# A change to a kernel

A Trainium2 kernel in raw Bass. Each change is traced through the code before it is run; then its result is given, and at the end why.

## The inputs

The reference program's inputs, by name, type and shape:

~~~text
x: float32 [32, 32, 256]
cond_2048: float32 [32, 256]
L0_cond_coupling: float32 [256, 256]
L0_cond_bias: float32 [256]
L0_ffn_router_w: float32 [256, 32]
L0_ffn_w_gate: float32 [32, 256, 96]
L0_ffn_w_up: float32 [32, 256, 96]
L0_ffn_w_down: float32 [32, 96, 256]
L0_ffn_ws_gate: float32 [256, 512]
L0_ffn_ws_up: float32 [256, 512]
L0_ffn_ws_down: float32 [512, 256]
~~~

## The kernel

This version passes the check below.

~~~python
import concourse.bass as bass
from concourse import mybir
from contextlib import ExitStack
F32 = mybir.dt.float32
F16 = mybir.dt.float16
ALU = mybir.AluOpType
ACT = mybir.ActivationFunctionType
P = 128
B, T, H = 32, 32, 256
E, I, SI, TOPK = 32, 96, 512, 4
NH = H // P
SPC = P // B
NC = T // SPC
SW = NH * B
GT = 4
GC = GT * P
NG = (E * I + SI) // GC
NGR = E * I // GC
UW = 8 * I
NU = E // 8 + 1
GATE, UP, DOWN = range(3)
ORDER = [(0, GATE), (0, UP), (1, GATE), (1, UP), (2, GATE), (2, UP), (3, GATE), (3, UP), (0, DOWN),
         (4, GATE), (4, UP), (1, DOWN), (2, DOWN), (3, DOWN), (4, DOWN)]
HID = NG * GC
STG = 4 * SPC
WARM = 3
DT, EPS, ALPHA, BETA, CLAMP = 0.01, 0.08, 0.7, 0.8, 20.0
CQ = [DT / 2, DT / 2, DT, DT / 6]
CP = [v * EPS for v in CQ]
PSHIFT = ALPHA / BETA
WSCALE = 16.0
CSCALE = 1.0 / WSCALE / 16.0
LOW = -1.0e30
HIGH = 1.0e30
def build(nc, x, cond, coupling, bias, router_w, w_gate, w_up, w_down, ws_gate, ws_up, ws_down, out):
    ctx = ExitStack()
    with ctx:
        def sb(name, shape, dt=F32):
            return ctx.enter_context(nc.sbuf_tensor(name, shape, dt))
        def pb(name, shape, dt=F32):
            return ctx.enter_context(nc.psum_tensor(name, shape, dt))
        def sem(name):
            return ctx.enter_context(nc.semaphore(name))
        x_tok = sb("x_tok", [P, NC, H])
        drive = sb("drive", [P, NC, NH, SPC, B])
        drive_now = sb("drive_now", [P, NH, SPC, B])
        bias_row = sb("bias_row", [NH, P])
        bias_dt = sb("bias_dt", [P, NH])
        cond_row = sb("cond_row", [B, H])
        coup_row = sb("coup_row", [P, NH, H])
        coup_hi = sb("coup_hi", [P, NH, H], F16)
        coup_lo = sb("coup_lo", [P, NH, H], F16)
        router = sb("router", [P, NH, E])
        identf = sb("identf", [P, P])
        ident16 = sb("ident16", [P, P], F16)
        q_new = sb("q_new", [P, NH, SPC, B])
        q_raw = sb("q_raw", [P, NH, B])
        q_hi = sb("q_hi", [P, NH, SPC, B], F16)
        q_lo = sb("q_lo", [P, NH, SPC, B], F16)
        tok_hi = sb("tok_hi", [P, NH, SPC * B], F16)
        tok_lo = sb("tok_lo", [P, NH, SPC * B], F16)
        y = sb("y", [P, 3, NH, B])
        th = sb("th", [P, NH, B])
        th_hi = sb("th_hi", [P, NH, B], F16)
        th_lo = sb("th_lo", [P, NH, B], F16)
        sq = sb("sq", [P, NH, B])
        cubic = sb("cubic", [P, NH, B])
        base = sb("base", [P, NH, B])
        qdp = sb("qdp", [P, 4, NH, B])
        qd_half = sb("qd_half", [P, NH, B])
        qd_full = sb("qd_full", [P, NH, B])
        dq = sb("dq", [P, 3, NH, B])
        dsum = sb("dsum", [P, 5, NH, B])
        slope = sb("slope", [P, NH, B])
        pk = sb("pk", [P, 4, NH, B])
        psum = sb("psum", [P, 4, NH, B])
        p_three = sb("p_three", [P, NH, B])
        p_clip = sb("p_clip", [P, NH, B])
        stage_g = sb("stage_g", [P, 2, NH, UW])
        stage_u = sb("stage_u", [P, 2, NH, UW])
        stage_d = sb("stage_d", [P, 2, UW // P, H])
        wg_hi = sb("wg_hi", [P, NH, HID], F16)
        wg_lo = sb("wg_lo", [P, NH, HID], F16)
        wu_hi = sb("wu_hi", [P, NH, HID], F16)
        wu_lo = sb("wu_lo", [P, NH, HID], F16)
        wd = sb("wd", [P, HID // P, 2, H], F16)
        silu = sb("silu", [P, 4, GC])
        hid = sb("hid", [P, NG, GC])
        hid_hi = sb("hid_hi", [P, NG, GC], F16)
        hid_lo = sb("hid_lo", [P, NG, GC], F16)
        hidT = sb("hidT", [P, NG, 2 * GT, P], F16)
        logit = sb("logit", [P, E + TOPK])
        top8 = sb("top8", [P, 8])
        half_max = sb("half_max", [P, 1])
        tz = sb("tz", [P, E])
        ez_den = sb("ez_den", [P, E])
        ez_rec = sb("ez_rec", [P, E])
        ez = sb("ez", [P, E])
        marked = sb("marked", [P, E + TOPK])
        ez_top = sb("ez_top", [P, E])
        ez_sum = sb("ez_sum", [P, 1])
        ez_inv = sb("ez_inv", [P, 1])
        comb = sb("comb", [P, E])
        part = sb("part", [P, H])
        primer = sb("primer", [P, 1])
        ps_gate = [pb(f"ps_gate{i}", [P, GC]) for i in range(2)]
        ps_up = [pb(f"ps_up{i}", [P, GC]) for i in range(3)]
        ps_hidT = pb("ps_hidT", [P, 2 * GT, P], F16)
        ps_out = pb("ps_out", [P, 2 * H])
        ps_scan = pb("ps_scan", [P, GC])
        ps_logit = ps_scan[:, SW:SW + E]
        ps_coupled = ps_scan[:, 0:SW].rearrange("p (n b) -> p n b", n=NH)
        cond_in, bias_in, coup_in, router_in = sem("cond_in"), sem("bias_in"), sem("coup_in"), sem("router_in")
        x0_in, x_in = sem("x0_in"), sem("x_in")
        w_in = [[sem(f"w{kind}_in{u}") for kind in "gud"] for u in range(NU)]
        zeroed, ident_ok, consts_ok, primed = sem("zeroed"), sem("ident_ok"), sem("consts_ok"), sem("primed")
        coup_mm, coup_hi_ok, coup_lo_ok, cond_mm, bias_mm = (
            sem("coup_mm"), sem("coup_hi_ok"), sem("coup_lo_ok"), sem("cond_mm"), sem("bias_mm"))
        bias_ok, xT_mm, drive_ok = sem("bias_ok"), sem("xT_mm"), sem("drive_ok")
        drive_now_ok = sem("drive_now_ok")
        w_hi_ok, w_lo_ok = sem("w_hi_ok"), sem("w_lo_ok")
        y_ok, pk_ok, coupled = sem("y_ok"), sem("pk_ok"), sem("coupled")
        th_hi_ok, th_ok, th_lo_ok = sem("th_hi_ok"), sem("th_ok"), sem("th_lo_ok")
        sq_ok, qd_ok, dq_ok, dsum_ok, dsum4_ok = (
            sem("sq_ok"), sem("qd_ok"), sem("dq_ok"), sem("dsum_ok"), sem("dsum4_ok"))
        qdp_pool, qdp_ok = sem("qdp_pool"), sem("qdp_ok")
        psum_ok, p_three_ok, p_clip_ok, p0_ok = sem("psum_ok"), sem("p_three_ok"), sem("p_clip_ok"), sem("p0_ok")
        slope_ok, cubic_ok, base_ok, raw_ok = (
            sem("slope_ok"), sem("cubic_ok"), sem("base_ok"), sem("raw_ok"))
        qhi_ok, qlo_ok, tok_ok = sem("qhi_ok"), sem("qlo_ok"), sem("tok_ok")
        gate_mm, up_mm, hidT_mm, down_mm = sem("gate_mm"), sem("up_mm"), sem("hidT_mm"), sem("down_mm")
        silu_ok, hid_ok, hhi_ok, hlo_ok, hidT_ok = (
            sem("silu_ok"), sem("hid_ok"), sem("hhi_ok"), sem("hlo_ok"), sem("hidT_ok"))
        logit_mm, logit_ok, half_ok, tz_ok = sem("logit_mm"), sem("logit_ok"), sem("half_ok"), sem("tz_ok")
        route_step = sem("route_step")
        part_ok, res_ok, out_sent = sem("part_ok"), sem("res_ok"), sem("out_sent")
        def up_bank(g):
            return ps_up[g % 2 if g < NG - 1 else 2]
        def silu_slot(g):
            return silu[:, g % 3 if g < NG - 1 else 3, :]
        def first(c):
            return isinstance(c, int) and c == 0
        def arg(s, k):
            return q_new[:, :, (s - 1) % SPC, :] if k == 0 else y[:, k - 1, :, :]
        def split_count(u, kind):
            return NH * (ORDER.index((u, kind)) + 1)
        def split_for_group(g):
            return max(split_count(u, UP) for u in range(min(NU - 1, ((g + 1) * GC - 1) // UW) + 1))
        def split_for_tile(t):
            u = min(NU - 1, t * P // UW)
            tiles = (UW if u < NU - 1 else SI) // P
            return split_count(u, DOWN) - (1 if t - u * UW // P < tiles // NH else 0)
        def weight_piece(u, kind, n):
            width = UW if u < NU - 1 else SI
            if kind != DOWN:
                cols = slice(u * UW, u * UW + width)
                hi, lo = ((wg_hi, wg_lo), (wu_hi, wu_lo))[kind]
                return (stage_g, stage_u)[kind][:, u % 2, n, 0:width], hi[:, n, cols], lo[:, n, cols]
            half = width // P // NH
            tiles = slice(u * UW // P + n * half, u * UW // P + (n + 1) * half)
            return stage_d[:, u % 2, n * half:(n + 1) * half, :], wd[:, tiles, 0, :], wd[:, tiles, 1, :]
        HIGH_AT = [1, 2, 4, 5, 6, 8, 10, 11, 13, 14]
        HIGH_AT += [STG + i for i in (0, 1, 2, 3, 4, 5, 8, 9, 10, 11, 12, 13, 14, 15)]
        HIGH_AT += [2 * STG + i for i in (1, 3, 4, 6, 8, 9)]
        LOW_AT = [2, 3, 5, 6, 7, 9, 11, 13, 14, 15]
        LOW_AT += [STG + i for i in (1, 2, 3, 5, 6, 7, 9, 10, 12, 12, 13, 14)]
        LOW_AT += [2 * STG + i for i in (0, 1, 3, 4, 5, 7, 9, 10)]
        def pieces_at(at, c):
            return [[n for n, stage in enumerate(at) if stage == c * STG + i] for i in range(STG)]
        HIGH_PIECES = [pieces_at(HIGH_AT, c) for c in range(3)]
        LOW_PIECES = [pieces_at(LOW_AT, c) for c in range(3)]
        NO_PIECES = [[]] * STG
        def ps_xT(c, n):
            bank = (ps_gate[1], ps_up[0], ps_up[1], ps_out)[c % 4]
            return bank[:, n * P:(n + 1) * P]
        TURN_LAG, DOWN_LAG = 4, 6
        BLOCK = 3 * H * GT + 2 * 3 * NH * GC + 2 * GT * P
        STEP_ENDS = [0.24, 0.48, 0.73, 1.0]
        ENDS = [(s + end) / SPC for s in range(SPC) for end in STEP_ENDS]
        def slot_at(b, columns):
            at = (b * BLOCK + columns) / (NG * BLOCK)
            return int(at) * STG + sum(at % 1 >= end for end in ENDS)
        MATRIX = [[] for _ in range(2 * STG)]
        for b in range(NG + DOWN_LAG):
            cols = 0
            for i in range(GT):
                if b >= DOWN_LAG:
                    MATRIX[slot_at(b, cols)].append(("down", b - DOWN_LAG, i))
                cols += 3 * H
            for i in range(3 * NH):
                if b < NG:
                    MATRIX[slot_at(b, cols)].append(("gate", b, i))
                cols += GC
            if TURN_LAG <= b < NG + TURN_LAG:
                MATRIX[slot_at(b, cols)].append(("turn", b - TURN_LAG, 0))
            cols += 2 * GT * P
            for i in range(3 * NH):
                if b < NG:
                    MATRIX[slot_at(b, cols)].append(("up", b, i))
                cols += GC
        def after(kind, g):
            return max(i for i, units in enumerate(MATRIX) if any(u[:2] == (kind, g) for u in units)) + 1
        def segments(g):
            out, unit, end = [], g * GC, (g + 1) * GC
            while unit < end:
                e = unit // I
                stop = min(end, (e + 1) * I if e < E else unit + GC // 4)
                out.append((e if e < E else None, unit - g * GC, stop - g * GC))
                unit = stop
            return out
        ROUTE_PICK, ROUTE_WEIGHTS = 2, 3
        VECTOR, SCALAR = ([[] for _ in range(2 * STG)] for _ in range(2))
        vector_load, scalar_load = [0] * STG, [0] * STG
        vector_load[ROUTE_PICK] = vector_load[ROUTE_WEIGHTS] = 400
        VECTOR_ROOM, SCALAR_ROOM = 1180, 1060
        def place(table, load, room, item, columns, slot):
            while load[slot % STG] + columns > room:
                slot += 1
            load[slot % STG] += columns
            table[slot].append(item)
            return slot
        at = after("down", NG - 1)
        for j in range(2):
            at = place(VECTOR, vector_load, VECTOR_ROOM, ("finish", 0, j), H + 60, at)
        for g in range(NG):
            at = place(SCALAR, scalar_load, SCALAR_ROOM if g < NG - 1 else 2 * SCALAR_ROOM, ("silu", g, 0), GC,
                       min(after("gate", g), STG - 1))
            at = max(at, after("up", g) + 1)
            for j, (_, a, b) in enumerate(segments(g)):
                at = place(VECTOR, vector_load, VECTOR_ROOM, ("product", g, j), b - a + 100, at)
            at = place(SCALAR, scalar_load, SCALAR_ROOM, ("high", g, 0), GC, at + 1)
            for j in range(2):
                at = place(VECTOR, vector_load, VECTOR_ROOM, ("low", g, j), GC // 2 + 60, at + 1 - j)
            assert at <= after("turn", g) - 1
            at = after("turn", g)
            for j in range(2):
                at = place(SCALAR, scalar_load, SCALAR_ROOM, ("turned", g, j), GC, at)
        block = ctx.enter_context(nc.Block())
        @block.sync
        def _(sp):
            steps = x.rearrange("b (c s) h -> s b c h", s=SPC)
            sp.dma_start(cond_row[:, :], cond).then_inc(cond_in, 16)
            sp.dma_start(coup_row[:, :, :], coupling.rearrange("(n p) k -> p n k", p=P)).then_inc(coup_in, 16)
            sp.dma_start(bias_row[:, :], bias.rearrange("(n p) -> n p", p=P)).then_inc(bias_in, 16)
            for s in range(SPC):
                sp.dma_start(x_tok[s * B:(s + 1) * B, 0, :], steps[s, :, 0, :]).then_inc(x0_in, 16)
            for n, (u, kind) in enumerate(ORDER):
                if n == 3:
                    for s in range(SPC):
                        sp.dma_start(x_tok[s * B:(s + 1) * B, 1:NC, :], steps[s, :, 1:NC, :]).then_inc(x_in, 16)
                    sp.dma_start(router[:, :, :], router_w.rearrange("(n p) e -> p n e", p=P)).then_inc(router_in, 16)
                if u >= 2:
                    sp.wait_ge(w_hi_ok, split_count(u - 2, kind))
                    sp.wait_ge(w_lo_ok, split_count(u - 2, kind))
                routed = u < NU - 1
                if kind == DOWN:
                    wd_rows = w_down.rearrange("e i h -> (e i) h")[u * UW:(u + 1) * UW, :] if routed else ws_down
                    sp.dma_start(stage_d[:, u % 2, 0:wd_rows.shape[0] // P, :],
                                 wd_rows.rearrange("(t p) h -> p t h", p=P)).then_inc(w_in[u][kind], 16)
                    continue
                dst, w, ws = ((stage_g, w_gate, ws_gate), (stage_u, w_up, ws_up))[kind]
                for half in range(NH):
                    rows = slice(half * P, (half + 1) * P)
                    if routed:
                        sp.dma_start(dst[:, u % 2, half, :].rearrange("p (e i) -> p e i", i=I),
                                     w[8 * u:8 * u + 8, rows, :].rearrange("e p i -> p e i"))\
                            .then_inc(w_in[u][kind], 16)
                    else:
                        sp.dma_start(dst[:, u % 2, half, 0:SI], ws[rows, :]).then_inc(w_in[u][kind], 16)
            outs = out.rearrange("b (c s) h -> c s b h", s=SPC)
            for c in range(NC):
                sp.wait_ge(res_ok, c + 1)
                for s in range(SPC):
                    sp.dma_start(outs[c, s], x_tok[s * B:(s + 1) * B, c, :]).then_inc(out_sent, 16)
            sp.wait_ge(out_sent, 16 * NC * SPC)
        @block.gpsimd
        def _(pool):
            nc.gpsimd.memset(identf[:, :], 0.0).then_inc(zeroed, 1)
            nc.gpsimd.memset(ident16[:, :], 0.0).then_inc(zeroed, 1)
            pool.wait_ge(zeroed, 2)
            pool.wait_ge(primed, 1)
            for m in (identf, ident16):
                nc.gpsimd.affine_select(out=m[:, :], in_=m[:, :], compare_op=ALU.not_equal, fill=1.0, base=0,
                                        pattern=[[-1, P]], channel_multiplier=1).then_inc(ident_ok, 1)
            def sums(c, s, k):
                n, done = c * STG + 4 * s + k, c * SPC + s
                add, sub = ALU.add, ALU.subtract
                tt = nc.gpsimd.tensor_tensor
                q, d = arg(s, 0), drive_now[:, :, s, :]
                def tanh_low():
                    pool.wait_ge(th_ok, n + 1)
                    tt(th_lo[:, :, :], th[:, :, :], th_hi[:, :, :], sub).then_inc(th_lo_ok, 1)
                pool.wait_ge(y_ok, n + 1)
                if k == 0:
                    if s == 0:
                        if first(c):
                            pool.wait_ge(drive_ok, NH)
                        else:
                            pool.wait_ge(drive_now_ok, c)
                    tt(qd_half[:, :, :], q, d, add).then_inc(qd_ok, 1)
                    tanh_low()
                    pool.wait_ge(qd_ok, 2 * done + 1)
                    tt(qd_full[:, :, :], qd_half[:, :, :], d, add).then_inc(qd_ok, 1)
                    pool.wait_ge(p0_ok, done + 1)
                    tt(qdp[:, 0, :, :], qd_half[:, :, :], pk[:, 0, :, :], sub).then_inc(qdp_pool, 1)
                    return
                if k == 1:
                    pool.wait_ge(pk_ok, 3 * done + 1)
                    tt(qdp[:, 1, :, :], qd_half[:, :, :], pk[:, 1, :, :], sub).then_inc(qdp_pool, 1)
                    tanh_low()
                    tt(dq[:, 0, :, :], arg(s, k), q, sub).then_inc(dq_ok, 1)
                    pool.wait_ge(dq_ok, 3 * done + 1)
                    tt(dsum[:, 0, :, :], dq[:, 0, :, :], d, add).then_inc(dsum_ok, 1)
                    return
                if k == 2:
                    tt(dq[:, 1, :, :], arg(s, k), q, sub).then_inc(dq_ok, 1)
                    tanh_low()
                    pool.wait_ge(dq_ok, 3 * done + 2)
                    pool.wait_ge(dsum_ok, 4 * done + 1)
                    tt(dsum[:, 1, :, :], dsum[:, 0, :, :], dq[:, 1, :, :], add).then_inc(dsum_ok, 1)
                    pool.wait_ge(dsum_ok, 4 * done + 2)
                    tt(dsum[:, 2, :, :], dsum[:, 1, :, :], dq[:, 1, :, :], add).then_inc(dsum_ok, 1)
                    pool.wait_ge(pk_ok, 3 * (done + 1))
                    pool.wait_ge(dsum_ok, 4 * done + 3)
                    tt(dsum[:, 3, :, :], dsum[:, 2, :, :], pk[:, 3, :, :], sub).then_inc(dsum_ok, 1)
                    tt(psum[:, 0, :, :], pk[:, 1, :, :], pk[:, 2, :, :], add).then_inc(psum_ok, 1)
                    return
                tanh_low()
                for i in range(3):
                    pool.wait_ge(psum_ok, 4 * done + i + 1)
                    tt(psum[:, i + 1, :, :], psum[:, i, :, :], pk[:, (2, 3, 0)[i], :, :], (add, add, sub)[i])\
                        .then_inc(psum_ok, 1)
            def q_low(c, s):
                n = c * SPC + s + 1
                pool.wait_ge(y_ok, 4 * n + 1)
                pool.wait_ge(qhi_ok, n)
                if s == 0 and not first(c):
                    pool.wait_ge(tok_ok, 2 * c)
                nc.gpsimd.tensor_tensor(q_lo[:, :, s, :], q_new[:, :, s, :], q_hi[:, :, s, :], ALU.subtract)\
                    .then_inc(qlo_ok, 1)
            def chunk(c):
                for s in range(SPC):
                    for k in range(4):
                        sums(c, s, k)
                        if k == 0 and s > 0:
                            q_low(c, s - 1)
                q_low(c, SPC - 1)
            nc.gpsimd.memset(logit[:, :], LOW).then_inc(consts_ok, 1)
            nc.gpsimd.memset(drive[:, NC - 1, :, :, :], 0.0).then_inc(consts_ok, 1)
            chunk(0)
            with pool.Fori(1, NC) as c:
                chunk(c)
        @block.scalar
        def _(act):
            act.wait_ge(zeroed, 2)
            nc.scalar.activation(primer[:, :], identf[:, 0:1], ACT.Silu).then_inc(primed, 1)
            act.wait_ge(coup_mm, 1)
            nc.scalar.activation(coup_hi[:, :, :], ps_gate[0][:, :].rearrange("p (n m) -> p n m", n=NH), ACT.Copy,
                                 scale=WSCALE).then_inc(coup_hi_ok, 1)
            act.wait_ge(bias_mm, 1)
            nc.scalar.activation(bias_dt[:, :], ps_up[2][:, 0:NH], ACT.Copy, scale=DT / 2, bias=-PSHIFT * DT / 2)\
                .then_inc(bias_ok, 1)
            act.wait_ge(bias_ok, 1)
            def drive_of(c):
                act.wait_ge(xT_mm, c + 1)
                for n in range(NH):
                    to = drive_now[:, n, :, :] if c == 0 else drive[:, c - 1, n, :, :]
                    nc.scalar.activation(to, ps_xT(c, n).rearrange("p (s b) -> p s b", b=B),
                                         ACT.Identity, scale=DT / 2, bias=bias_dt[:, n:n + 1]).then_inc(drive_ok, 1)
            def tanh(c, s, k):
                act.wait_ge(y_ok, c * STG + 4 * s + k + 1)
                nc.scalar.activation(th_hi[:, :, :], arg(s, k), ACT.Tanh).then_inc(th_hi_ok, 1)
                nc.scalar.activation(th[:, :, :], arg(s, k), ACT.Tanh).then_inc(th_ok, 1)
                nc.scalar.activation(sq[:, :, :], arg(s, k), ACT.Square).then_inc(sq_ok, 1)
            def new_p(c, s):
                act.wait_ge(p_clip_ok, c * SPC + s)
                nc.scalar.activation(pk[:, 0, :, :], p_clip[:, :, :], ACT.Copy, scale=1 / 3).then_inc(p0_ok, 1)
            def q_high(c, s):
                act.wait_ge(y_ok, 4 * (c * SPC + s + 1) + 1)
                if s == 0 and not first(c):
                    act.wait_ge(tok_ok, 2 * c)
                nc.scalar.activation(q_hi[:, :, s, :], q_new[:, :, s, :], ACT.Copy).then_inc(qhi_ok, 1)
            def split_high(piece):
                (u, kind), n = ORDER[piece // NH], piece % NH
                if n == 0:
                    act.wait_ge(w_in[u][kind], 16 if kind == DOWN else 16 * NH)
                src, hi, _ = weight_piece(u, kind, n)
                nc.scalar.activation(hi, src, ACT.Copy, scale=WSCALE).then_inc(w_hi_ok, 1)
            def silu_of(f, g):
                act.wait_ge(gate_mm, NG * f + g + 1)
                if 3 <= g < NG - 1:
                    act.wait_ge(hid_ok, NG * f + g - 2)
                elif g < 3 and not first(f):
                    act.wait_ge(hid_ok, NG * f + g - 3)
                nc.scalar.activation(silu_slot(g), ps_gate[g % 2][:, :], ACT.Silu, scale=1 / WSCALE)\
                    .then_inc(silu_ok, 1)
            def hidden_high(f, g):
                act.wait_ge(hid_ok, NG * f + g + 1)
                nc.scalar.activation(hid_hi[:, g, :], hid[:, g, :], ACT.Copy).then_inc(hhi_ok, 1)
            def hidden_turned(f, g, j):
                act.wait_ge(hidT_mm, NG * f + g + 1)
                half = slice(j * GT, (j + 1) * GT)
                nc.scalar.activation(hidT[:, g, half, :], ps_hidT[:, half, :], ACT.Copy).then_inc(hidT_ok, 1)
            def route_tanh(f):
                act.wait_ge(half_ok, f + 1)
                nc.scalar.activation(tz[:, :], logit[:, 0:E], ACT.Tanh, scale=0.5, bias=half_max[:, 0:1])\
                    .then_inc(tz_ok, 1)
            def ffn_work(f, items):
                for kind, g, j in items:
                    if kind == "silu":
                        silu_of(f, g)
                    elif kind == "high":
                        hidden_high(f, g)
                    else:
                        hidden_turned(f, g, j)
            def chunk(c, scan, ffn, pieces, before=True):
                for i in range(STG):
                    s, k = i // 4, i % 4
                    if scan:
                        tanh(c, s, k)
                        if k == 0 and not (first(c) and s == 0):
                            new_p(c, s)
                        if k == 0 and s > 0:
                            q_high(c, s - 1)
                    if ffn and i == ROUTE_PICK:
                        route_tanh(c - 1)
                    for piece in pieces[i]:
                        split_high(piece)
                    if scan and not ffn and i > STG - NC:
                        drive_of(i - (STG - NC))
                    if ffn and before:
                        ffn_work(c - 2, SCALAR[i + STG])
                    if ffn:
                        ffn_work(c - 1, SCALAR[i])
                if scan:
                    q_high(c, SPC - 1)
            drive_of(0)
            chunk(0, True, False, HIGH_PIECES[0])
            chunk(1, True, True, HIGH_PIECES[1], before=False)
            chunk(2, True, True, HIGH_PIECES[2])
            with act.Fori(3, NC) as c:
                chunk(c, True, True, NO_PIECES)
            chunk(NC, False, True, NO_PIECES)
            for i in range(STG, 2 * STG):
                ffn_work(NC - 1, SCALAR[i])
        @block.vector
        def _(dve):
            stt, tt, ts = nc.vector.scalar_tensor_tensor, nc.vector.tensor_tensor, nc.vector.tensor_scalar
            dve.wait_ge(coup_hi_ok, 1)
            stt(out=coup_lo[:, :, :], in0=ps_gate[0][:, :].rearrange("p (n m) -> p n m", n=NH), scalar=WSCALE,
                in1=coup_hi[:, :, :], op0=ALU.mult, op1=ALU.subtract).then_inc(coup_lo_ok, 1)
            dve.wait_ge(cond_mm, 1)
            c0 = ps_coupled
            nc.vector.tensor_copy(q_new[:, :, SPC - 1, :], c0).then_inc(y_ok, 1)
            ts(pk[:, 0, :, :], c0, -PSHIFT, DT / 2, ALU.add, ALU.mult).then_inc(p0_ok, 1)
            def before_coupling(c, s, k):
                n, done = c * STG + 4 * s + k, c * SPC + s
                yk, q = arg(s, k), arg(s, 0)
                dve.wait_ge(y_ok, n + 1)
                if k > 0:
                    dve.wait_ge(pk_ok, 3 * done + k)
                    stt(out=slope[:, :, :], in0=pk[:, k, :, :], scalar=-BETA * 2 / DT, in1=yk,
                        op0=ALU.mult, op1=ALU.add).then_inc(slope_ok, 1)
                if k == 3:
                    tt(dq[:, 2, :, :], yk, q, ALU.subtract).then_inc(dq_ok, 1)
                if k == 2:
                    dve.wait_ge(qd_ok, 2 * done + 2)
                    stt(out=qdp[:, 2, :, :], in0=pk[:, 2, :, :], scalar=-2.0, in1=qd_full[:, :, :],
                        op0=ALU.mult, op1=ALU.add).then_inc(qdp_ok, 1)
                dve.wait_ge(sq_ok, n + 1)
                stt(out=cubic[:, :, :], in0=sq[:, :, :], scalar=-3.0, in1=yk, op0=ALU.add, op1=ALU.mult)\
                    .then_inc(cubic_ok, 1)
                if k == 0:
                    dve.wait_ge(p0_ok, done + 1)
                    stt(out=slope[:, :, :], in0=pk[:, 0, :, :], scalar=-BETA * 2 / DT, in1=yk,
                        op0=ALU.mult, op1=ALU.add).then_inc(slope_ok, 1)
                if k < 3:
                    dve.wait_ge(slope_ok, n + 1)
                    stt(out=pk[:, k + 1, :, :], in0=slope[:, :, :], scalar=CP[k] * DT / 2, in1=pk[:, 0, :, :],
                        op0=ALU.mult, op1=ALU.add).then_inc(pk_ok, 1)
                    dve.wait_ge(cubic_ok, n + 1)
                else:
                    dve.wait_ge(dsum_ok, 4 * (done + 1))
                    dve.wait_ge(dq_ok, 3 * (done + 1))
                    tt(dsum[:, 4, :, :], dsum[:, 3, :, :], dq[:, 2, :, :], ALU.add).then_inc(dsum4_ok, 1)
                    dve.wait_ge(dsum4_ok, done + 1)
                    stt(out=qdp[:, 3, :, :], in0=dsum[:, 4, :, :], scalar=1 / 3, in1=q,
                        op0=ALU.mult, op1=ALU.add).then_inc(qdp_ok, 1)
                if k < 2:
                    dve.wait_ge(qdp_pool, 2 * done + k + 1)
                else:
                    dve.wait_ge(qdp_ok, 2 * done + k - 1)
                stt(out=base[:, :, :], in0=cubic[:, :, :], scalar=-CQ[k] / 3, in1=qdp[:, k, :, :],
                    op0=ALU.mult, op1=ALU.add).then_inc(base_ok, 1)
            def after_coupling(c, s, k):
                n, done = c * STG + 4 * s + k, c * SPC + s
                dve.wait_ge(base_ok, n + 1)
                dve.wait_ge(coupled, n + 1)
                if k < 3:
                    stt(out=y[:, k, :, :], in0=ps_coupled, scalar=CQ[k] / WSCALE, in1=base[:, :, :],
                        op0=ALU.mult, op1=ALU.add).then_inc(y_ok, 1)
                    return
                stt(out=q_raw[:, :, :], in0=ps_coupled, scalar=CQ[3] / WSCALE, in1=base[:, :, :],
                    op0=ALU.mult, op1=ALU.add).then_inc(raw_ok, 1)
                dve.wait_ge(raw_ok, done + 1)
                if s == 0 and not first(c):
                    dve.wait_ge(logit_mm, c)
                ts(q_new[:, :, s, :], q_raw[:, :, :], CLAMP, -CLAMP, ALU.min, ALU.max).then_inc(y_ok, 1)
                dve.wait_ge(psum_ok, 4 * (done + 1))
                stt(out=p_three[:, :, :], in0=slope[:, :, :], scalar=3 * CP[3] * DT / 2, in1=psum[:, 3, :, :],
                    op0=ALU.mult, op1=ALU.add).then_inc(p_three_ok, 1)
                dve.wait_ge(p_three_ok, done + 1)
                ts(p_clip[:, :, :], p_three[:, :, :], 3 * (CLAMP - PSHIFT) * DT / 2, 3 * (-CLAMP - PSHIFT) * DT / 2,
                   ALU.min, ALU.max).then_inc(p_clip_ok, 1)
            def next_drive(c):
                if first(c):
                    dve.wait_ge(drive_ok, NH * NC)
                    dve.wait_ge(consts_ok, 2)
                dve.wait_ge(dsum_ok, 4 * (SPC * (c + 1) - 1) + 1)
                nc.vector.tensor_copy(drive_now[:, :, :, :], drive[:, c, :, :, :]).then_inc(drive_now_ok, 1)
            def copy_chunk(c, after_ffn):
                if after_ffn:
                    dve.wait_ge(up_mm, NG * c)
                dve.wait_ge(qhi_ok, SPC * (c + 1))
                nc.vector.tensor_copy(tok_hi[:, :, :], q_hi[:, :, :, :].rearrange("p n s b -> p n (s b)"))\
                    .then_inc(tok_ok, 1)
                dve.wait_ge(qlo_ok, SPC * (c + 1))
                nc.vector.tensor_copy(tok_lo[:, :, :], q_lo[:, :, :, :].rearrange("p n s b -> p n (s b)"))\
                    .then_inc(tok_ok, 1)
            def split_low(piece):
                (u, kind), n = ORDER[piece // NH], piece % NH
                dve.wait_ge(w_hi_ok, piece + 1)
                src, hi, lo = weight_piece(u, kind, n)
                stt(out=lo, in0=src, scalar=WSCALE, in1=hi, op0=ALU.mult, op1=ALU.subtract).then_inc(w_lo_ok, 1)
            LINKS = 10
            def route_pick(f):
                r = LINKS * f
                dve.wait_ge(logit_mm, f + 1)
                if first(f):
                    dve.wait_ge(consts_ok, 1)
                nc.vector.tensor_copy(logit[:, 0:E], ps_logit).then_inc(route_step, 1)
                nc.vector.max(out=top8[:, :], in_=ps_logit).then_inc(route_step, 1)
                dve.wait_ge(route_step, r + 2)
                nc.vector.memset(top8[:, TOPK:8], LOW).then_inc(route_step, 1)
                dve.wait_ge(route_step, r + 3)
                ts(half_max[:, :], top8[:, 0:1], -0.5, None, ALU.mult).then_inc(half_ok, 1)
                nc.vector.match_replace(out=marked[:, :], in_to_replace=top8[:, :], in_values=logit[:, :],
                                        imm_value=HIGH).then_inc(route_step, 1)
            def route_weights(f):
                r = LINKS * f
                if not first(f):
                    dve.wait_ge(hid_ok, NG * f)
                dve.wait_ge(tz_ok, f + 1)
                ts(ez_den[:, :], tz[:, :], -1.0, 1.0, ALU.mult, ALU.add).then_inc(route_step, 1)
                dve.wait_ge(route_step, r + 5)
                nc.vector.reciprocal(ez_rec[:, :], ez_den[:, :]).then_inc(route_step, 1)
                dve.wait_ge(route_step, r + 6)
                stt(out=ez[:, :], in0=tz[:, :], scalar=1.0, in1=ez_rec[:, :], op0=ALU.add, op1=ALU.mult)\
                    .then_inc(route_step, 1)
                dve.wait_ge(route_step, r + 7)
                stt(out=ez_top[:, :], in0=marked[:, 0:E], scalar=HIGH, in1=ez[:, :], op0=ALU.is_ge, op1=ALU.mult,
                    accum_out=ez_sum[:, :]).then_inc(route_step, 1)
                dve.wait_ge(route_step, r + 8)
                nc.vector.reciprocal(ez_inv[:, :], ez_sum[:, :]).then_inc(route_step, 1)
                dve.wait_ge(route_step, r + 9)
                ts(comb[:, :], ez_top[:, :], ez_inv[:, 0:1], CSCALE, ALU.mult, ALU.mult).then_inc(route_step, 1)
            def hidden(f, g, j):
                if j == 0:
                    dve.wait_ge(silu_ok, NG * f + g + 1)
                    dve.wait_ge(up_mm, NG * f + g + 1)
                    if g == 0:
                        dve.wait_ge(route_step, LINKS * (f + 1))
                e, a, b = segments(g)[j]
                last = stt(out=hid[:, g, a:b], in0=up_bank(g)[:, a:b],
                           scalar=CSCALE if e is None else comb[:, e:e + 1], in1=silu_slot(g)[:, a:b],
                           op0=ALU.mult, op1=ALU.mult)
                if j == len(segments(g)) - 1:
                    last.then_inc(hid_ok, 1)
            def hidden_low(f, g, j):
                if j == 0:
                    dve.wait_ge(hhi_ok, NG * f + g + 1)
                half = slice(j * GC // 2, (j + 1) * GC // 2)
                tt(hid_lo[:, g, half], hid[:, g, half], hid_hi[:, g, half], ALU.subtract).then_inc(hlo_ok, 1)
            def finish(f, j):
                if j == 0:
                    dve.wait_ge(down_mm, NG * (f + 1))
                    tt(part[:, :], ps_out[:, H:2 * H], x_tok[:, f, :], ALU.add).then_inc(part_ok, 1)
                else:
                    dve.wait_ge(part_ok, f + 1)
                    tt(x_tok[:, f, :], ps_out[:, 0:H], part[:, :], ALU.add).then_inc(res_ok, 1)
            def ffn_work(f, items):
                for kind, g, j in items:
                    if kind == "product":
                        hidden(f, g, j)
                    elif kind == "low":
                        hidden_low(f, g, j)
                    else:
                        finish(f, j)
            def chunk(c, scan, ffn, pieces, before=True):
                for i in range(STG):
                    s, k = i // 4, i % 4
                    for piece in pieces[i]:
                        split_low(piece)
                    if ffn and before:
                        ffn_work(c - 2, VECTOR[i + STG])
                    if ffn:
                        ffn_work(c - 1, VECTOR[i])
                    if ffn and i == ROUTE_PICK:
                        route_pick(c - 1)
                    if ffn and i == ROUTE_WEIGHTS:
                        route_weights(c - 1)
                    if scan:
                        before_coupling(c, s, k)
                    if ffn and i == 0:
                        copy_chunk(c - 1, before)
                    if scan:
                        after_coupling(c, s, k)
                    if scan and i == STG - 1:
                        next_drive(c)
            chunk(0, True, False, LOW_PIECES[0])
            chunk(1, True, True, LOW_PIECES[1], before=False)
            chunk(2, True, True, LOW_PIECES[2])
            with dve.Fori(3, NC) as c:
                chunk(c, True, True, NO_PIECES)
            chunk(NC, False, True, NO_PIECES)
            for i in range(STG, 2 * STG):
                ffn_work(NC - 1, VECTOR[i])
        @block.tensor
        def _(pe):
            mm = nc.tensor.matmul
            def x_transposed(c):
                if c == 0:
                    pe.wait_ge(x0_in, 16 * SPC)
                elif c == 1:
                    pe.wait_ge(x_in, 16 * SPC)
                if c >= 4:
                    pe.wait_ge(drive_ok, NH * (c - 3))
                for n in range(NH):
                    last = nc.tensor.transpose(ps_xT(c, n), x_tok[:, c, n * P:(n + 1) * P], identf[:, :])
                last.then_inc(xT_mm, 1)
            def keep_busy():
                for _ in range(3):
                    mm(ps_gate[0][:, :], coup_hi[:, 0, 0:P], coup_hi[:, :, :].rearrange("p n m -> p (n m)"),
                       start=True, stop=True)
            def logits(f):
                for n in range(NH):
                    last = mm(ps_logit, q_new[:, n, :, :].rearrange("p s b -> p (s b)"), router[:, n, :],
                              start=(n == 0), stop=(n == NH - 1))
                last.then_inc(logit_mm, 1)
            def couple(c, s, k, route):
                n = c * STG + 4 * s + k
                pe.wait_ge(th_hi_ok, n + 1)
                if route == "logits":
                    logits(c - 1)
                elif route == "picked":
                    pe.wait_ge(half_ok, c)
                for m in range(NH):
                    to = slice(m * P, (m + 1) * P)
                    acc = ps_scan[:, m * B:(m + 1) * B]
                    mm(acc, coup_hi[:, 0, to], th_hi[:, 0, :], start=True, stop=False)
                    mm(acc, coup_hi[:, 1, to], th_hi[:, 1, :], start=False, stop=False)
                    mm(acc, coup_lo[:, 0, to], th_hi[:, 0, :], start=False, stop=False)
                    mm(acc, coup_lo[:, 1, to], th_hi[:, 1, :], start=False, stop=False)
                    pe.wait_ge(th_lo_ok, n + 1)
                    mm(acc, coup_hi[:, 0, to], th_lo[:, 0, :], start=False, stop=False)
                    last = mm(acc, coup_hi[:, 1, to], th_lo[:, 1, :], start=False, stop=True)
                last.then_inc(coupled, 1)
            def project(ps, hi, lo, g, i):
                n, term = i // 3, i % 3
                tok, w = ((tok_hi, hi), (tok_hi, lo), (tok_lo, hi))[term]
                return mm(ps[:, :], tok[:, n, :], w[:, n, g * GC:(g + 1) * GC], start=(i == 0), stop=(i == 3 * NH - 1))
            def unit(f, kind, g, i):
                n = NG * f + g
                if kind == "gate":
                    if i == 0:
                        if g == 0:
                            pe.wait_ge(tok_ok, 2 * (f + 1))
                        if first(f):
                            pe.wait_ge(w_lo_ok, split_for_group(g))
                        if g >= 2:
                            pe.wait_ge(silu_ok, n - 1)
                        elif g == 0 and not first(f):
                            pe.wait_ge(silu_ok, n)
                    last = project(ps_gate[g % 2], wg_hi, wg_lo, g, i)
                    if i == 3 * NH - 1:
                        last.then_inc(gate_mm, 1)
                elif kind == "up":
                    if i == 0:
                        if 2 <= g < NG - 1:
                            pe.wait_ge(hid_ok, n - 1)
                        elif g < 2 and not first(f):
                            pe.wait_ge(hid_ok, n - 2)
                    last = project(up_bank(g), wu_hi, wu_lo, g, i)
                    if i == 3 * NH - 1:
                        last.then_inc(up_mm, 1)
                elif kind == "turn":
                    pe.wait_ge(hlo_ok, 2 * (n + 1))
                    if g > 0 or not first(f):
                        pe.wait_ge(hidT_ok, 2 * n)
                    for t in range(2 * GT):
                        src = (hid_hi, hid_lo)[t // GT][:, g, t % GT * P:(t % GT + 1) * P]
                        last = nc.tensor.transpose(ps_hidT[:, t, :], src, ident16[:, :])
                    last.then_inc(hidT_mm, 1)
                else:
                    if i == 0:
                        pe.wait_ge(hidT_ok, 2 * (n + 1))
                        if g == 0 and not first(f):
                            pe.wait_ge(res_ok, f)
                    tile, final = g * GT + i, g == NG - 1 and i == GT - 1
                    if first(f):
                        pe.wait_ge(w_lo_ok, split_for_tile(tile))
                    mm(ps_out[:, :], hidT[:, g, i, :], wd[:, tile, :, :].rearrange("p a h -> p (a h)"),
                       start=(g == 0 and i == 0), stop=False, skip_group_check=True)
                    last = mm(ps_out[:, H:2 * H], hidT[:, g, GT + i, :], wd[:, tile, 0, :],
                              start=False, stop=final, skip_group_check=True)
                    if i == GT - 1:
                        last.then_inc(down_mm, 1)
            def chunk(c, scan, ffn, before=True):
                if ffn and first(c - 1):
                    pe.wait_ge(router_in, 16)
                    pe.wait_ge(drive_ok, NH * NC)
                for i in range(STG):
                    s, k = i // 4, i % 4
                    if scan and not ffn and i > STG - NC:
                        x_transposed(i - (STG - NC))
                    if scan:
                        couple(c, s, k, {ROUTE_PICK - 1: "logits", ROUTE_PICK: "picked"}.get(i) if ffn else None)
                    elif ffn and i == ROUTE_PICK - 1:
                        logits(c - 1)
                    if scan and not ffn and i >= STG - WARM:
                        keep_busy()
                    if ffn and before:
                        for kind, g, j in MATRIX[i + STG]:
                            unit(c - 2, kind, g, j)
                    if ffn:
                        for kind, g, j in MATRIX[i]:
                            unit(c - 1, kind, g, j)
            pe.wait_ge(ident_ok, 2)
            pe.wait_ge(coup_in, 16)
            for n in range(NH):
                for m in range(NH):
                    last = nc.tensor.transpose(ps_gate[0][:, n * H + m * P:n * H + (m + 1) * P],
                                               coup_row[:, m, n * P:(n + 1) * P], identf[:, :])
            last.then_inc(coup_mm, 1)
            pe.wait_ge(cond_in, 16)
            for n in range(NH):
                last = nc.tensor.transpose(ps_scan[:, n * B:(n + 1) * B], cond_row[:, n * P:(n + 1) * P],
                                           identf[0:B, 0:B])
            last.then_inc(cond_mm, 1)
            pe.wait_ge(bias_in, 16)
            nc.tensor.transpose(ps_up[2][:, 0:NH], bias_row[:, :], identf[0:NH, 0:NH]).then_inc(bias_mm, 1)
            x_transposed(0)
            pe.wait_ge(coup_lo_ok, 1)
            pe.wait_ge(p0_ok, 1)
            chunk(0, True, False)
            chunk(1, True, True, before=False)
            chunk(2, True, True)
            with pe.Fori(3, NC) as c:
                chunk(c, True, True)
            chunk(NC, False, True)
            for i in range(STG, 2 * STG):
                for kind, g, j in MATRIX[i]:
                    unit(NC - 1, kind, g, j)
_INS = ["x", "cond_2048", "L0_cond_coupling", "L0_cond_bias", "L0_ffn_router_w", "L0_ffn_w_gate", "L0_ffn_w_up",
        "L0_ffn_w_down", "L0_ffn_ws_gate", "L0_ffn_ws_up", "L0_ffn_ws_down"]
_OUTS = [((B, T, H), "float32")]
def kernel(**inputs):
    import numpy as _np
    import concourse.bacc as _bacc
    from concourse import mybir as _mybir
    from concourse.bass_utils import run_bass_kernel_spmd as _run
    nc = _bacc.Bacc("TRN2", target_bir_lowering=False, num_devices=1)
    arrays, args = {}, []
    for name in _INS:
        a = _np.ascontiguousarray(inputs[name])
        arrays[f"in_{name}_dram"] = a
        args.append(nc.dram_tensor(f"in_{name}_dram", a.shape, _mybir.dt.from_np(a.dtype), kind="ExternalInput").ap())
    for i, (shape, dtype) in enumerate(_OUTS):
        dt = _mybir.dt.from_np(_np.dtype(dtype))
        args.append(nc.dram_tensor(f"out_{i}_dram", shape, dt, kind="ExternalOutput").ap())
    build(nc, *args)
    r = _run(nc, [arrays], core_ids=[0])
    return r.results[0]["out_0_dram"]
~~~

## The check

Each version is built for the chip and then run in the instruction-level simulator with its race detector on. The run must end, and the outputs must be finite and agree with the reference within bounds. A version can fail by a data race, a semaphore race, a deadlock, NaN or inf, wrong values, a read of memory that it has not written, or a refusal by the build. The simulator fills memory that was never written with NaN and refuses most reads of bytes that still belong to an earlier tile.

## Change 1, to the kernel above

~~~diff
--- before.py
+++ after.py
@@ -131,8 +131,7 @@
         gate_mm, up_mm, hidT_mm, down_mm = sem("gate_mm"), sem("up_mm"), sem("hidT_mm"), sem("down_mm")
         silu_ok, hid_ok, hhi_ok, hlo_ok, hidT_ok = (
             sem("silu_ok"), sem("hid_ok"), sem("hhi_ok"), sem("hlo_ok"), sem("hidT_ok"))
-        logit_mm, logit_ok, half_ok, tz_ok = sem("logit_mm"), sem("logit_ok"), sem("half_ok"), sem("tz_ok")
-        route_step = sem("route_step")
+        logit_mm, route_step, tz_ok = sem("logit_mm"), sem("route_step"), sem("tz_ok")
         part_ok, res_ok, out_sent = sem("part_ok"), sem("res_ok"), sem("out_sent")
         def up_bank(g):
             return ps_up[g % 2 if g < NG - 1 else 2]
@@ -191,13 +190,13 @@
                 if b < NG:
                     MATRIX[slot_at(b, cols)].append(("gate", b, i))
                 cols += GC
-            if TURN_LAG <= b < NG + TURN_LAG:
-                MATRIX[slot_at(b, cols)].append(("turn", b - TURN_LAG, 0))
-            cols += 2 * GT * P
             for i in range(3 * NH):
                 if b < NG:
                     MATRIX[slot_at(b, cols)].append(("up", b, i))
                 cols += GC
+            if TURN_LAG <= b < NG + TURN_LAG:
+                MATRIX[slot_at(b, cols)].append(("turn", b - TURN_LAG, 0))
+            cols += 2 * GT * P
         def after(kind, g):
             return max(i for i, units in enumerate(MATRIX) if any(u[:2] == (kind, g) for u in units)) + 1
         def segments(g):
@@ -208,10 +207,14 @@
                 out.append((e if e < E else None, unit - g * GC, stop - g * GC))
                 unit = stop
             return out
-        ROUTE_PICK, ROUTE_WEIGHTS = 2, 3
+        ROUTE_PICK = 1
+        ROUTE_AT = [ROUTE_PICK] * 5 + [2] * 3 + [3] * 3
+        LINKS = len(ROUTE_AT)
         VECTOR, SCALAR = ([[] for _ in range(2 * STG)] for _ in range(2))
-        vector_load, scalar_load = [0] * STG, [0] * STG
-        vector_load[ROUTE_PICK] = vector_load[ROUTE_WEIGHTS] = 400
+        vector_load, scalar_load = [0, 0, 0, 200] * SPC, [0] * STG
+        for link, i in enumerate(ROUTE_AT):
+            VECTOR[i].append(("route", link, 0))
+            vector_load[i] += 90
         VECTOR_ROOM, SCALAR_ROOM = 1180, 1060
         def place(table, load, room, item, columns, slot):
             while load[slot % STG] + columns > room:
@@ -402,7 +405,7 @@
                 half = slice(j * GT, (j + 1) * GT)
                 nc.scalar.activation(hidT[:, g, half, :], ps_hidT[:, half, :], ACT.Copy).then_inc(hidT_ok, 1)
             def route_tanh(f):
-                act.wait_ge(half_ok, f + 1)
+                act.wait_ge(route_step, LINKS * f + 4)
                 nc.scalar.activation(tz[:, :], logit[:, 0:E], ACT.Tanh, scale=0.5, bias=half_max[:, 0:1])\
                     .then_inc(tz_ok, 1)
             def ffn_work(f, items):
@@ -422,7 +425,7 @@
                             new_p(c, s)
                         if k == 0 and s > 0:
                             q_high(c, s - 1)
-                    if ffn and i == ROUTE_PICK:
+                    if ffn and i == ROUTE_PICK + 1:
                         route_tanh(c - 1)
                     for piece in pieces[i]:
                         split_high(piece)
@@ -532,38 +535,47 @@
                 dve.wait_ge(w_hi_ok, piece + 1)
                 src, hi, lo = weight_piece(u, kind, n)
                 stt(out=lo, in0=src, scalar=WSCALE, in1=hi, op0=ALU.mult, op1=ALU.subtract).then_inc(w_lo_ok, 1)
-            LINKS = 10
-            def route_pick(f):
-                r = LINKS * f
-                dve.wait_ge(logit_mm, f + 1)
-                if first(f):
-                    dve.wait_ge(consts_ok, 1)
-                nc.vector.tensor_copy(logit[:, 0:E], ps_logit).then_inc(route_step, 1)
-                nc.vector.max(out=top8[:, :], in_=ps_logit).then_inc(route_step, 1)
-                dve.wait_ge(route_step, r + 2)
-                nc.vector.memset(top8[:, TOPK:8], LOW).then_inc(route_step, 1)
-                dve.wait_ge(route_step, r + 3)
-                ts(half_max[:, :], top8[:, 0:1], -0.5, None, ALU.mult).then_inc(half_ok, 1)
-                nc.vector.match_replace(out=marked[:, :], in_to_replace=top8[:, :], in_values=logit[:, :],
-                                        imm_value=HIGH).then_inc(route_step, 1)
-            def route_weights(f):
-                r = LINKS * f
-                if not first(f):
-                    dve.wait_ge(hid_ok, NG * f)
-                dve.wait_ge(tz_ok, f + 1)
-                ts(ez_den[:, :], tz[:, :], -1.0, 1.0, ALU.mult, ALU.add).then_inc(route_step, 1)
-                dve.wait_ge(route_step, r + 5)
-                nc.vector.reciprocal(ez_rec[:, :], ez_den[:, :]).then_inc(route_step, 1)
-                dve.wait_ge(route_step, r + 6)
-                stt(out=ez[:, :], in0=tz[:, :], scalar=1.0, in1=ez_rec[:, :], op0=ALU.add, op1=ALU.mult)\
-                    .then_inc(route_step, 1)
-                dve.wait_ge(route_step, r + 7)
-                stt(out=ez_top[:, :], in0=marked[:, 0:E], scalar=HIGH, in1=ez[:, :], op0=ALU.is_ge, op1=ALU.mult,
-                    accum_out=ez_sum[:, :]).then_inc(route_step, 1)
-                dve.wait_ge(route_step, r + 8)
-                nc.vector.reciprocal(ez_inv[:, :], ez_sum[:, :]).then_inc(route_step, 1)
-                dve.wait_ge(route_step, r + 9)
-                ts(comb[:, :], ez_top[:, :], ez_inv[:, 0:1], CSCALE, ALU.mult, ALU.mult).then_inc(route_step, 1)
+            def route(f, link):
+                def after_links(n):
+                    dve.wait_ge(route_step, LINKS * f + n)
+                if link == 0:
+                    dve.wait_ge(logit_mm, f + 1)
+                    if first(f):
+                        dve.wait_ge(consts_ok, 1)
+                    step = nc.vector.tensor_copy(logit[:, 0:E], ps_logit)
+                elif link == 1:
+                    step = nc.vector.max(out=top8[:, :], in_=ps_logit)
+                elif link == 2:
+                    after_links(2)
+                    step = nc.vector.memset(top8[:, TOPK:8], LOW)
+                elif link == 3:
+                    after_links(3)
+                    step = ts(half_max[:, :], top8[:, 0:1], -0.5, None, ALU.mult)
+                elif link == 4:
+                    step = nc.vector.match_replace(out=marked[:, :], in_to_replace=top8[:, :], in_values=logit[:, :],
+                                                   imm_value=HIGH)
+                elif link == 5:
+                    dve.wait_ge(tz_ok, f + 1)
+                    step = ts(ez_den[:, :], tz[:, :], -1.0, 1.0, ALU.mult, ALU.add)
+                elif link == 6:
+                    after_links(6)
+                    step = nc.vector.reciprocal(ez_rec[:, :], ez_den[:, :])
+                elif link == 7:
+                    after_links(7)
+                    step = stt(out=ez[:, :], in0=tz[:, :], scalar=1.0, in1=ez_rec[:, :], op0=ALU.add, op1=ALU.mult)
+                elif link == 8:
+                    after_links(8)
+                    step = stt(out=ez_top[:, :], in0=marked[:, 0:E], scalar=HIGH, in1=ez[:, :], op0=ALU.is_ge,
+                               op1=ALU.mult, accum_out=ez_sum[:, :])
+                elif link == 9:
+                    after_links(9)
+                    step = nc.vector.reciprocal(ez_inv[:, :], ez_sum[:, :])
+                else:
+                    if not first(f):
+                        dve.wait_ge(hid_ok, NG * f - 1)
+                    after_links(10)
+                    step = ts(comb[:, :], ez_top[:, :], ez_inv[:, 0:1], CSCALE, ALU.mult, ALU.mult)
+                step.then_inc(route_step, 1)
             def hidden(f, g, j):
                 if j == 0:
                     dve.wait_ge(silu_ok, NG * f + g + 1)
@@ -594,6 +606,8 @@
                         hidden(f, g, j)
                     elif kind == "low":
                         hidden_low(f, g, j)
+                    elif kind == "route":
+                        route(f, g)
                     else:
                         finish(f, j)
             def chunk(c, scan, ffn, pieces, before=True):
@@ -601,14 +615,11 @@
                     s, k = i // 4, i % 4
                     for piece in pieces[i]:
                         split_low(piece)
-                    if ffn and before:
-                        ffn_work(c - 2, VECTOR[i + STG])
-                    if ffn:
-                        ffn_work(c - 1, VECTOR[i])
-                    if ffn and i == ROUTE_PICK:
-                        route_pick(c - 1)
-                    if ffn and i == ROUTE_WEIGHTS:
-                        route_weights(c - 1)
+                    for n in range(max(len(VECTOR[i]), len(VECTOR[i + STG]))):
+                        if ffn:
+                            ffn_work(c - 1, VECTOR[i][n:n + 1])
+                        if ffn and before:
+                            ffn_work(c - 2, VECTOR[i + STG][n:n + 1])
                     if scan:
                         before_coupling(c, s, k)
                     if ffn and i == 0:
@@ -653,7 +664,7 @@
                 if route == "logits":
                     logits(c - 1)
                 elif route == "picked":
-                    pe.wait_ge(half_ok, c)
+                    pe.wait_ge(route_step, LINKS * (c - 1) + 2)
                 for m in range(NH):
                     to = slice(m * P, (m + 1) * P)
                     acc = ps_scan[:, m * B:(m + 1) * B]
@@ -726,6 +737,7 @@
                     if scan:
                         couple(c, s, k, {ROUTE_PICK - 1: "logits", ROUTE_PICK: "picked"}.get(i) if ffn else None)
                     elif ffn and i == ROUTE_PICK - 1:
+                        pe.wait_ge(y_ok, NC * STG + 1)
                         logits(c - 1)
                     if scan and not ffn and i >= STG - WARM:
                         keep_busy()
~~~

### Trace

1. Hunks in order.
   - Semaphores: `half_ok` and `logit_ok` go; `logit_mm, route_step, tz_ok` stay.
   - `MATRIX`: "turn" moves behind "up" in each block. Touches `ps_hidT`, `ps_up`.
   - `ROUTE_PICK` 2 to 1; `ROUTE_AT` has 11 links in slots 1, 2, 3; `LINKS` is 11; `vector_load` changes, so all `VECTOR`/`SCALAR` slots may move.
   - `route_tanh` waits `route_step` 11f+4 and runs at slot 2.
   - `route_pick`/`route_weights` become `route(f, link)`; the `hid_ok` wait becomes `NG * f - 1`, before `comb` only.
   - The vector `chunk` interleaves the items of c-1 and c-2.
   - PE: "picked" waits `route_step` 11(c-1)+2; the last chunk's logits wait `y_ok` 129.

2. Names. `half_ok` was used in `route_tanh`, `couple` and `route_pick`; all are replaced. `logit_ok` had no use. `LINKS` now lives in `build`, visible to all three engines. `ROUTE_WEIGHTS` has no reader left. Closed.

3. MATRIX by hand. NG=7, STG=16, BLOCK=3072+6144+1024=10240, lap 71680. Slot ends are 4300.8, 8601.6, 13081.6, 17920 and then repeat every 17920. Offsets in a block: gate 3072..5632, up 6144..8704, turn 9216, down 0..2304.
   - Last gate, g0..6: slots 1, 3, 5, 8, 10, 12, 15.
   - Last up: 2, 4, 6, 8, 11, 13, 15.
   - Turn: 11, 13, 15, 18, 20, 22, 24.
   - Down: 13-14, 16, 18, 20-21, 22-23, 25, 27.

4. Placement by hand. Vector loads start with slot 1 at 450, slot 2 at 270, slot 3 at 470, and slots 7, 11, 15 at 200. Both finishes go to 28.
   - Products: g0 in 4 (1112); g1 in 6-7; g2 in 8; g3 in 10-11; g4 in 13; g5 in 15 with its last segment in 16; g6 in 17 (three) and 18.
   - Low: 6, 9, 10, 14, 16, 18, 21.
   - High: 5, 8, 9, 13, 15, 17, 20.
   - Silu: 2, 4, 6, 9, 11, 13, 15.
   - Turned: 12, 14, 16, 19, 21 and 22, 23, 26.
   The assert compares low with the turn slots 11, 13, 15, 18, 20, 22, 24 and holds each time, so the build does not stop there.

5. Could a lap overtake the earlier one, so that counted semaphores name the wrong group? Product 6 of f-1 is in slots 1-2 and product 0 of f in 4. Low 6 is in 5, low 0 in 6. High 6 is in 4, high 0 in 5. Turned 6 is in 10, turned 0 in 12. Turn 6 is in 8, turn 0 in 11. Down 6 is in 11, down 0 in 13. Every count keeps group order, low by one slot only.

6. Does a wait point to later work on its own queue, or round a cycle?
   - Up 2, 3, 4, 5 start in slots 6, 8, 10, 12; products 0, 1, 2, 3 end in 4, 7, 8, 11. Up 0 in slot 1 needs `hid_ok` 7f-2 (product 4, old slot 13); up 1 in 3 needs 7f-1 (product 5, slot 0).
   - Gates 2..6 start in 5, 7, 9, 12, 14; silu 0..4 are in 2, 4, 6, 9, 11. Gate starts did not move, so the first chunk's `w_lo_ok` waits meet the same piece tables.
   - Turn 5 in 22 needs both halves of turned 4, the second in scalar slot 22. Scalar's slot 6 runs tanh, then `SCALAR[22]`, whose `hidT_mm` came from PE slot 20. `couple` for that slot precedes turn 5 in PE order, and nothing before turned 4 needs turn 5. No cycle.
   - Finish in 28 follows down 6 in 27; down 0 in 13 needs `res_ok` f from slot 12.

7. The interleave. Slot 1 reads link 0, product 6.0, link 1, product 6.1, link 2, product 6.2, links 3, 4. Product 6 needs up 6 and silu 6, both from the earlier chunk's slot 15. Slot 2 reads link 5, low 5.0, link 6, low 5.1, link 7, product 6.3. Link 5 waits `tz_ok`; scalar does high 5 in slot 1, then tanh of slot 2, then `route_tanh`, which needs only link 3 from DVE slot 1. Low 5 gets its `hhi_ok` from that earlier high. Slot 3 holds links 8-10. Nothing blocks.

8. Link counts. At f=0: link 2 waits 2, link 3 waits 3, link 6 waits 6, links 7 to 10 wait 7 to 10. Link 4 carries no wait, yet it follows link 3's wait of 3 in DVE's strict FIFO, which covers copy, max and memset. Link 8 reads `marked` from link 4, the fifth increment, covered by 8. `route_tanh` waits 4, so `half_max` and `logit` are complete. Products wait 11(f+1), all links. The Trainium skill warns that DRAIN alone does not make a same-engine read-after-write safe; each dependent link here has a semaphore wait.

9. Is `hid_ok` 7f-1 too small before `comb` is overwritten? It covers groups 0..5 of f-1. Group 6 begins at unit 3072 = E*I, so `segments` gives `None` and uses `CSCALE`. No reader of the old `comb` is left. Links 5-9 now run before that wait, but write `ez_*`, which products never read. At f=0 it is skipped; at f=7 it is 48, reached by slot 0.

10. The PSUM bank `ps_scan`. Logits now go in slot 0, after `th_hi_ok` n+1. That follows `y_ok` 16c+1: all four `q_new` steps of chunk c-1 are written and DVE's last `ps_coupled` read is done. Slot 0's coupling then overwrites other columns; `start=True` clears bits, not data, so the logits stay, as the Trainium skill states for PSUM. Could DVE read `ps_logit` while PE still couples? DVE's slot 0 `after_coupling` waits `coupled` n+1 before slot 1's link 0. Could slot 1's coupling collide with link 0 or 1? "picked" waits 11f+2, both readers complete; later links read SBUF. `q_new` step 0 is rewritten in slot 3 after `logit_mm` c.

11. Chunk 8 has no coupling, hence the new `pe.wait_ge(y_ok, NC * STG + 1)` = 129. `y_ok` has 1 initial plus 128 increments, exactly 129, the last being the final clamp after the last bank read. Router data: `router_in` is waited at the head of chunk 1, before slot 0. The memset of `logit` is guarded by `consts_ok` in link 0.

12. Reuse. `tz` f is written after 11f+4, past all links of f-1. `logit` and `half_max` are rewritten after the former link 5 saw `tz_ok`. Silu slot 3 and `ps_up[2]` carry no direct wait for g=6, but silu 5 (`hid_ok` 7f+3) and up 5 (7f+4) precede on their queues and exceed 7f. `hidT`, `hid_hi` and `hid_lo` stay ordered through `hidT_mm` and `hhi_ok`.

13. No fault survives. The riskiest new access is link 0/1's read of `ps_scan` one slot earlier, closed by `pe.wait_ge(route_step, LINKS * (c - 1) + 2)`; at the tail, the logits' write to `ps_scan` is closed by the `y_ok` wait of 129. Next is the looser `hid_ok` wait, closed by `None` for group 6. Remaining doubt lies in the hand-made slot tables. The forecast is a pass.

Verdict before the run: it passes the check (chance of passing: 90 in 100).

### Result

The version passed the check.

## Why change 1 passed

A near version failed with a data race:

~~~text
PsumBankConflict: PSUM bank conflict (core 0): DVE READ(ps_scan) and the earlier PE WRITE(ps_scan) both use PSUM bank 7, partitions 0-31, and nothing orders them: the earlier instruction is PE instruction #2876 and engine DVE is only synchronized with PE instructions through #2859.
Prior Instruction I-4831 :  PE Matmult out=[dt.float32@ps_scan_set+64:[[512, 128], [1, 32]]] in=[dt.float32@router_set+32:[[64, 128], [1, 32]], dt.float32@q_new_set+128:[[256, 128], [1, 128]]] start_tensor_calc=False stop_tensor_calc=True tile_size=(128, 128) tile_position=(0, 0)  update:S[logit_mm]++1
[cut]
~~~

From that version to this one:

~~~diff
--- before.py
+++ after.py
@@ -738,4 +738,5 @@
                         couple(c, s, k, {ROUTE_PICK - 1: "logits", ROUTE_PICK: "picked"}.get(i) if ffn else None)
                     elif ffn and i == ROUTE_PICK - 1:
+                        pe.wait_ge(y_ok, NC * STG + 1)
                         logits(c - 1)
                     if scan and not ffn and i >= STG - WARM:
~~~

The fragile place is `ps_scan`, one PSUM bank that holds both the coupling columns and the logits. With `ROUTE_PICK = 1`, logits are issued in slot 0, ahead of that slot's `MATRIX` units. In chunks 1 to 7, `couple` first waits on `th_hi_ok`, whose tanh waited `y_ok` 16c+1, so DVE has finished the previous chunk's last bank read and `q_new` write.

Chunk 8 has no coupling, so it needs `pe.wait_ge(y_ok, NC * STG + 1)`: 1 initial plus 128 increments gives 129, the last from the final clamp.

The near version lacks only that line. Its message names the final logits matmul (it increments `logit_mm`, writes at column 64 and does not start a group) against a DVE read in bank 7, with DVE synchronized only through PE #2859 while the matmul is #2876. The DVE read is likely the last `q_raw` read; the cut text does not name it. Distinct columns do not help: the PSUM page says to guard by bank × quadrant.

In the kernel before the change, logits sat in slot 1, behind gate 0 in slot 0, whose `tok_ok` 16 wait followed DVE's scan work. The message shows the bank conflict only; without the wait, logits could also read `q_new` before its last write.

On a chip. No chip run of this version is shown, and a pass in the simulator leaves that open.

The trace in hindsight. Step 11 decided it: it counted 129 and placed the final clamp after the last bank read; step 10 covered chunks 1 to 7 through `th_hi_ok`. The slot tables of steps 3 and 4 recount exactly, and the looser `hid_ok` bound in step 9 holds because group 6 starts at unit 3072 = `E * I` and uses `CSCALE`. The pass settles the doubt left about the hand-made tables for the simulator only. No step rested on a left-out line.

To carry over. When a PE write into a shared PSUM bank moves earlier in a software pipeline, find which wait ordered it behind the other engine's reads in every chunk, and check the tail chunk separately where the usual coupling step is absent.
